# A change to a kernel

A Trainium2 kernel in raw Bass. Each change is traced through the code before it is run; then its result is given, and at the end why.

## The inputs

From the reference program:

~~~python
kernel_name = 'mk_conv_attn_hybrid_d2_conv_nchw256_r2_8558f2'
~~~

The reference program's inputs, by name, type and shape:

~~~text
x: float32 [8, 128, 32, 32]
L0_conv_dw_w: float32 [128, 1, 3, 3]
L0_conv_dw_b: float32 [128]
L0_conv_om_w: float32 [216, 128]
L0_conv_om_b: float32 [216]
L0_conv_vp_w: float32 [128, 128]
L0_conv_vp_b: float32 [128]
L0_conv_op_w: float32 [128, 128]
L1_attn_Wq: float32 [128, 256]
L1_attn_bq: float32 [256]
L1_attn_Wk: float32 [128, 256]
L1_attn_bk: float32 [256]
L1_attn_Wv: float32 [128, 128]
L1_attn_bv: float32 [128]
L1_attn_Wo: float32 [128, 128]
L1_attn_bo: float32 [128]
L1_attn_rel_bias: float32 [8, 65]
L1_attn_ln1_g: float32 [128]
L1_attn_ln1_b: float32 [128]
L1_attn_W_lin: float32 [128, 128]
L1_attn_b_lin: float32 [128]
L1_attn_ln2_g: float32 [128]
L1_attn_ln2_b: float32 [128]
L1_ffn_Wr: float32 [128, 8]
L1_ffn_br: float32 [8]
L1_ffn_ln_g: float32 [8, 128]
L1_ffn_ln_b: float32 [8, 128]
L1_ffn_W1: float32 [8, 128, 512]
L1_ffn_b1: float32 [8, 512]
L1_ffn_W2: float32 [8, 512, 128]
L1_ffn_b2: float32 [8, 128]
~~~

## The kernel

This version passes the check below. Parts that the changes do not touch are left out, as marked.

~~~python
from contextlib import ExitStack
import concourse.bass as bass
from concourse import mybir
ALU = mybir.AluOpType
ACT = mybir.ActivationFunctionType
AX = mybir.AxisListType
F32 = mybir.dt.float32
I32 = mybir.dt.int32
BF16 = mybir.dt.bfloat16
U32 = mybir.dt.uint32
P = 128
IMAGES, SIDE = 8, 32
PIX = SIDE * SIDE
TOK = IMAGES * PIX
CH = 512
HALF = SIDE // 2
NCH = TOK // CH
TPC = CH // P
GROUPS, CG, K = 8, 16, 9
GK = GROUPS * K
WIN5 = 25
# ... lines 22 to 31 left out
BLOCKS = 2 * TOK // P + EXPERTS
# ... lines 33 to 38 left out
def sb(nc, st, name, shape, dt=F32):
    return st.enter_context(nc.sbuf_tensor(name, shape, dt))
def ps(nc, st, name, shape=(P, CH), dt=F32):
    return st.enter_context(nc.psum_tensor(name, list(shape), dt))
def sem(nc, st, name):
    return st.enter_context(nc.semaphore(name))
def front(nc, d, X, VP, OM, flag):
    with ExitStack() as st:
# ... lines 47 to 49 left out
        omT = sb(nc, st, "f_omT", [P, 3 * GK])
        omb = sb(nc, st, "f_omb", [P, 3 * GK])
# ... lines 52 to 99 left out
        with nc.Block() as block:
# ... lines 101 to 139 left out
            def _(dve):
                dve.wait_ge(w_in, 16 * 8)
                for k in range(PT):
                    dve.tensor_scalar(diag[k][:], ident[:], dww[:, k:k + 1], None, ALU.mult).then_inc(shaped, 1)
                dve.tensor_copy(dwbb[:], dwb[:].to_broadcast([P, P])).then_inc(shaped, 1)
# ... lines 145 to 155 left out
                dve.tensor_tensor(dev[:], mv[:, :, 0], p_stat[:, 0:8], ALU.subtract).then_inc(stat, 1)
                dve.tensor_copy(gmean[:], p_stat[:, 0:8]).then_inc(folded, 1)
                dve.wait_ge(stat, 2)
                dve.tensor_tensor(var[:], dev[:], dev[:], ALU.mult).then_inc(folded, 1)
# ... lines 160 to 164 left out
                dve.scalar_tensor_tensor(nb[:], gmean[:], -1.0, rs[:], ALU.mult, ALU.mult).then_inc(stat, 1)
                dve.wait_ge(biased, 1)
                dve.tensor_tensor(omb[:], omb[:], p_val[1][:, 0:3 * GK], ALU.add).then_inc(folded, 1)
                def taps(n, j):
# ... lines 169 to 171 left out
                    for k in range(PT, K):
                        for h in range(2):
# ... lines 174 to 179 left out
                                dve.wait_ge(tap_done, n * TD + 2 * (k - PT - 1) + h + 1)
                                before = out
                            dve.scalar_tensor_tensor(out, src, dww[:, k:k + 1], before, ALU.mult, ALU.add)\
                               .then_inc(tap_done, 1)
                def offsets(n, j):
                    for q in range(4):
                        dve.wait_ge(om_done, n * 4 + q + 1)
                        dve.tensor_tensor(
                            OM[:, bass.ds(n * 8 + 2 * q, 2), :],
                            p_om[q][:, 0:6 * GK].rearrange("p (t c) -> p t c", t=2),
                            omb[:].rearrange("p (t c) -> p t c", t=1).to_broadcast([P, 2, 3 * GK]),
                            ALU.add).then_inc(om_out, 1)
                    dve.wait_ge(om_out, n * 4 + 4)
                    dve.tensor_reduce(fmax[:, bass.ds(n, 1)], OM[:, bass.ds(n * 8, 8), 0:2 * GK],
                                      AX.XY, ALU.max, apply_absolute_value=True).then_inc(folded, 1)
                def image(n, j):
                    taps(n, j)
                    if not isinstance(n, int) or n:
                        offsets(n - 1, 1 - j)
                images(dve, image)
                offsets(IMAGES - 1, 1)
                dve.wait_ge(folded, 2 * IMAGES + 3)
                dve.tensor_reduce(fone[:], fmax[:], AX.X, ALU.max).then_inc(stat, 1)
                dve.wait_ge(avg, 3)
                dve.tensor_reduce(ftop[:], p_stat[0:1, 0:P], AX.X, ALU.max).then_inc(stat, 1)
                dve.wait_ge(stat, 7)
                dve.tensor_scalar(flag[:], ftop[:], 1.0, None, ALU.is_gt).then_inc(stat, 1)
            @block.tensor
            def _(pe):
                pe.wait_ge(w_in, 16 * 8)
                pe.wait_ge(shaped, PT + 1)
                pe.matmul(p_val[1][:, 0:3 * GK], dwbb[:], omT[:], start=True, stop=True).then_inc(biased, 1)
                pe.wait_ge(stat, 1)
                pe.matmul(p_stat[:, 0:8], g4[:], mv[:, :, 0], start=True, stop=True).then_inc(avg, 1)
                pe.wait_ge(stat, 3)
                pe.matmul(p_stat[:, 8:16], g4[:], var[:], start=True, stop=True).then_inc(avg, 1)
                pe.wait_ge(folded, IMAGES + 3)
                pe.wait_ge(rooted, 1)
                def offsets(n, j):
                    if not isinstance(n, int) or n:
                        pe.wait_ge(om_out, n * 4)
                    for q in range(4):
                        pe.wait_ge(tap_done, n * TD + (TD - 1 + q // 2))
                        for t in range(2):
                            last = pe.matmul(p_om[q][:, t * 3 * GK:(t + 1) * 3 * GK],
                                             omin[j][:, (2 * q + t) * P:(2 * q + t + 1) * P], omT[:],
                                             start=True, stop=True)
                        last.then_inc(om_done, 1)
                def image(n, j):
                    pe.wait_ge(normed, n + 1)
                    if not isinstance(n, int) or n:
                        pe.wait_ge(val_out, n * 2)
                    for h in range(2):
                        pe.matmul(p_val[h][:], vpT[:],
                                  xnp[j][:, 1 + h * HALF:1 + (h + 1) * HALF, 1:1 + SIDE],
                                  start=True, stop=True).then_inc(val_done, 1)
                    for h in range(2):
                        if not isinstance(n, int) or n:
                            pe.wait_ge(tap_done, n * TD - TD + h + 1)
                        for k in range(PT):
                            last = pe.matmul(p_dw[h][:], diag[k][:],
                                             xnp[j][:, k // 3 + h * HALF:k // 3 + (h + 1) * HALF,
                                                    k % 3:k % 3 + SIDE],
                                             start=(k == 0), stop=(k == PT - 1))
                        last.then_inc(dw_done, 1)
                    if not isinstance(n, int) or n:
                        offsets(n - 1, 1 - j)
                images(pe, image)
                offsets(IMAGES - 1, 1)
                pe.wait_ge(stat, 6)
                pe.transpose(p_stat[0:1, 0:P], fone[:], ident[:]).then_inc(avg, 1)
def sample_fast(nc, d, X, VP, OM):
    ROWS = 3 * GROUPS * 5
    pool_taps = (1, 5, 8, 12, 15, 19, 22)
    dve_taps = [t for t in range(WIN5) if t not in pool_taps]
    TAPS = dict(a=dve_taps[1::2], b=dve_taps[0::2], c=pool_taps)
    kind = {t: k for k in TAPS for t in TAPS[k]}
    NA, NBT, NC = (len(TAPS[k]) for k in "abc")
    ND = NA + NBT
    LAGS = dict(a=4, c=7)
# ... lines 260 to 265 stand in the diff
        opT = sb(nc, st, "s_opT", [P, P])
        zero = sb(nc, st, "s_zero", [P, 1])
# ... lines 268 to 274 stand in the diff
        prod_b = [sb(nc, st, f"s_pb{i}", [P, CH]) for i in range(3)]
        prod_c = [sb(nc, st, f"s_pc{i}", [P, CH]) for i in range(2)]
        wide = [sb(nc, st, f"s_wide{i}", [P, CH]) for i in range(2)]
        acc = [sb(nc, st, f"s_acc{j}", [P, CH]) for j in range(2)]
        NB = 4
# ... lines 280 to 286 stand in the diff
            return p_bc[bank_of["turn", r]][:].bitcast(BF16).rearrange("p (q w) -> p q w", q=2)
        w_in = sem(nc, st, "s_w_in")
        zeroed = sem(nc, st, "s_zeroed")
        cast = sem(nc, st, "s_cast")
# ... lines 291 to 296 stand in the diff
        mid = sem(nc, st, "s_mid")
        low = sem(nc, st, "s_low")
        turned = sem(nc, st, "s_turned")
        stored = sem(nc, st, "s_stored")
        bc = sem(nc, st, "s_bc")
        mul = sem(nc, st, "s_mul")
        widened = sem(nc, st, "s_widened")
        mul_c = sem(nc, st, "s_mul_c")
        summed = sem(nc, st, "s_summed")
        sum_a = sem(nc, st, "s_sum_a")
# ... lines 307 to 313 stand in the diff
            chunk(0, 0, 0)
            chunk(1, 1, 0)
            with eng.Fori(1, IMAGES - 1) as n:
                chunk(n * 2, 0, n)
                chunk(n * 2 + 1, 1, n)
            chunk(NCH - 2, 0, IMAGES - 1)
            chunk(NCH - 1, 1, IMAGES - 1)
        def window(n, h, t):
            y, x = t // 5, t % 5
            return VP[:, bass.ds(n, 1), h * HALF + y:h * HALF + y + HALF, x:x + SIDE] \
                .rearrange("p o a b -> p (o a) b")
        with nc.Block() as block:
            @block.sync
            def _(sp):
                sp.dma_start(prod_a[0][:, 0:P], d["c_ident"]).then_inc(w_in, 16)
                sp.dma_start(opT[:], d["op_wT"]).then_inc(w_in, 16)
                sp.dma_start(PR[0:ROWS].rearrange("p a b t k -> p (a b t k)")[:, 0:5 * P],
                             d["c_select"].rearrange("r b c -> r (b c)")).then_inc(w_in, 16)
            @block.gpsimd
            def _(pool):
                nc.gpsimd.memset(zero[:], 0.0).then_inc(zeroed, 1)
                def chunk(c, j, n):
                    for t in range(WIN5):
                        if kind[t] == "b" and t != TAPS["b"][0]:
                            b = TAPS["b"].index(t)
                            pool.wait_ge(mul, c * ND + dve_taps.index(t) + 1)
                            if b == 1:
                                if not known(c) or c >= 2:
                                    pool.wait_ge(outp, c - 1)
                                before = prod_b[0][:]
                            else:
                                pool.wait_ge(summed, c * (NBT - 1) + b - 1)
                                before = acc[j][:]
                            nc.gpsimd.tensor_tensor(acc[j][:], before, prod_b[b % 3][:], ALU.add)\
                              .then_inc(summed, 1)
                        if kind[t] == "c":
                            i = TAPS["c"].index(t)
                            k = (j * NC + i) % 2
                            pool.wait_ge(widened, c * NC + i + 1)
                            if not known(c) or c * NC + i >= 2:
                                pool.wait_ge(sum_c, c * NC + i - 1)
                            nc.gpsimd.tensor_tensor(
                                prod_c[k][:].rearrange("p (a b) -> p a b", a=HALF),
                                wide[k][:].rearrange("p (a b) -> p a b", a=HALF),
                                window(n, j, t), ALU.mult).then_inc(mul_c, 1)
                chunks(pool, chunk)
            @block.scalar
            def _(act):
                act.wait_ge(w_in, 48)
                act.wait_ge(zeroed, 1)
                act.activation(ident[:], prod_a[0][:, 0:P], ACT.Copy)\
                   .then_inc(cast, 1)
                act.activation(sel[:].rearrange("p b c -> p (b c)"),
                               PR[0:ROWS].rearrange("p a b t k -> p (a b t k)")[:, 0:5 * P], ACT.Copy)\
                   .then_inc(cast, 1)
                def factors(c):
                    off = OM[:, bass.ds(c * TPC, TPC), 0:2 * GK].rearrange("p t (a k) -> p a t k", a=2)
                    if not known(c) or c:
                        act.wait_ge(step, c * STEPS)
                    act.activation(fac[:, :, 1], off, ACT.Abs).then_inc(sized, 1)
                    act.activation(fac[:, :, 0], off, ACT.Relu, scale=-1.0)
# ... lines 375 to 395 stand in the diff
                        act.wait_ge(bc, (c - 1) * WIN5)
                    act.wait_ge(turned, c * 3 + r + 1)
                    q, w = 2 * r, min(2, 5 - 2 * r)
                    act.activation(AT[j][:, q:q + w], turns(r)[0:ROWS, 0:w], ACT.Copy).then_inc(stored, 1)
                def chunk(c, j, n):
                    for t in range(WIN5):
                        ahead = not known(c) or c + 1 < NCH
                        if ahead and t == 0:
                            take_high(c + 1)
                        if t == 2 and (not known(c) or c + 2 < NCH):
                            factors(c + 2)
                        if ahead and t == 5:
                            take_mid(c + 1)
                        if ahead and t in STORES:
                            store_rows(c + 1, 1 - j, STORES.index(t))
                        if kind[t] == "c":
                            i = TAPS["c"].index(t)
                            act.wait_ge(bc, c * WIN5 + t + 1)
                            if not known(c) or c * NC + i >= 2:
# ... lines 415 to 431 stand in the diff
                    if k == 0:
                        dve.wait_ge(sized, c * 2 + 2)
# ... lines 434 to 470 stand in the diff
                    if kind[t] == "a":
                        a = TAPS["a"].index(t)
                        out = prod_a[a % 3]
                        if not known(c) or c * NA + a >= 3:
                            dve.wait_ge(sum_a, c * NA + a - 2)
                    else:
                        b = TAPS["b"].index(t)
                        out = prod_b[b % 3]
                        if b >= 3:
                            dve.wait_ge(summed, c * (NBT - 1) + max(b - 3, 1))
                        elif not known(c) or c:
                            dve.wait_ge(summed, c * (NBT - 1) + b - 2)
                    dve.tensor_tensor(out[:].rearrange("p (a b) -> p a b", a=HALF),
                                      p_bc[bank_of["spread", t]][:].rearrange("p (a b) -> p a b", a=HALF),
                                      window(n, h, t), ALU.mult).then_inc(mul, 1)
                def residual(c, j):
                    dve.wait_ge(outp, c + 1)
                    cols = X[:, bass.ds(c * CH, CH)]
                    dve.tensor_tensor(cols, cols, p_out[j][:], ALU.add).then_inc(resid, 1)
                def chunk(c, j, n):
                    for t in range(WIN5):
                        if kind[t] != "c":
                            multiply(c, n, j, t)
                        if not known(c) or c + 1 < NCH:
                            if t == 1:
                                split_rest(c + 1)
                            if t == 5:
                                split_low(c + 1)
                        if (not known(c) or c + 2 < NCH) and 5 <= t < 5 + WEIGHT_STEPS:
                            weights(c + 2, t - 5)
                        if t == TAKE and (not known(c) or c):
                            residual(c - 1, 1 - j)
                dve.wait_ge(cast, 2)
                for k in range(WEIGHT_STEPS):
                    weights(0, k)
                split_rest(0)
                split_low(0)
                for k in range(WEIGHT_STEPS):
                    weights(1, k)
                chunks(dve, chunk)
                residual(NCH - 1, 1)
            @block.tensor
            def _(pe):
                pe.wait_ge(cast, 2)
                def free(c, place):
                    at, chunk = place - NB, c
                    if at < 0:
                        at, chunk = at + len(ORDER), c - 1
                        if known(c) and chunk < 0:
                            return
                    kind_, b = ORDER[at]
                    if kind_ == "turn":
                        if known(c) and chunk + 1 >= NCH:
                            free(chunk, at)
                        else:
                            pe.wait_ge(stored, (chunk + 1) * 3 + b + 1)
                    elif kind[b] == "c":
                        pe.wait_ge(widened, chunk * NC + TAPS["c"].index(b) + 1)
                    else:
                        pe.wait_ge(mul, chunk * ND + dve_taps.index(b) + 1)
                def turn(c, r):
                    if r == 0:
                        pe.wait_ge(low, c + 1)
                    if not known(c) or c:
                        free(c - 1, ORDER.index(("turn", r)))
                    for q in range(2 * r, min(2 * r + 2, 5)):
                        for t in range(TPC):
                            last = pe.transpose(turns(r)[0:ROWS, q % 2, t * P:(t + 1) * P],
                                                parts[:, t, q].rearrange("p a b -> p (a b)"), ident[:])
                    last.then_inc(turned, 1)
                def spread(c, j, t):
                    if t % 10 == 0:
                        pe.wait_ge(stored, 3 if known(c) and c == 0 else c * 3 + t // 10 + 1)
                    free(c, ORDER.index(("spread", t)))
                    pe.matmul(p_bc[bank_of["spread", t]][:], sel[:, t % 5, :], AT[j][:, t // 5, :],
                              start=True, stop=True).then_inc(bc, 1)
                def sum_up(c, j, t):
                    if kind[t] == "a":
                        a = TAPS["a"].index(t)
                        pe.wait_ge(mul, c * ND + dve_taps.index(t) + 1)
                        if a == 0 and (not known(c) or c >= 2):
# ... lines 552 to 554 left out
                    else:
                        i = TAPS["c"].index(t)
# ... lines 557 to 562 left out
                def sums_due(c, j, t):
                    for k in "ac":
                        b = t - LAGS[k]
                        if b < 0 and kind[b + WIN5] == k and (not known(c) or c):
                            sum_up(c - 1, 1 - j, b + WIN5)
                        if 0 <= b < WIN5 and kind[b] == k:
                            sum_up(c, j, b)
                def chunk(c, j, n):
                    for t in range(WIN5):
                        spread(c, j, t)
                        sums_due(c, j, t)
                        if t in ROUNDS and (not known(c) or c + 1 < NCH):
                            turn(c + 1, ROUNDS.index(t))
                        if t == CLOSE and (not known(c) or c):
# ... lines 577 to 580 left out
                for t in range(max(LAGS.values())):
                    for k in "ac":
                        b = t + WIN5 - LAGS[k]
                        if b < WIN5 and kind[b] == k:
                            sum_up(NCH - 1, 1, b)
                close(NCH - 1, 1)
def sample_general(nc, d, X, VP, OM, flag):
    TPI = PIX // P
    with ExitStack() as st:
# ... lines 590 to 593 left out
        kern = sb(nc, st, "g_kern", [P, 2, GK])
        pos = sb(nc, st, "g_pos", [P, 2, GK])
        W = [sb(nc, st, f"g_W{a}", [P, GK, SIDE]) for a in range(2)]
# ... lines 597 to 601 left out
        S = sb(nc, st, "g_S", [P, P])
# ... lines 603 to 611 left out
        step = sem(nc, st, "g_step")
# ... lines 613 to 624 left out
        with nc.Block() as block:
# ... lines 626 to 636 left out
            def _(dve):
                far = dve.value_load(flag[0:1, 0:1])
                with dve.If(far > 0):
                    dve.wait_ge(w_in, 16 * (IMAGES + 5))
                    with dve.Fori(0, IMAGES) as n:
# ... lines 642 to 645 left out
                        with dve.Fori(0, TPI) as t:
                            c = n * TPI + t
                            for a in range(2):
                                dve.scalar_tensor_tensor(
                                    pos[:, a], OM[:, bass.ds(c, 1), a * GK:(a + 1) * GK]
                                    .rearrange("p o k -> p (o k)"), pix[:, bass.ds(t, 1), a]
                                    , kern[:, a], ALU.add, ALU.add).then_inc(step, 1)
                            dve.wait_ge(step, c * 2 + 2)
                            for a in range(2):
                                dve.tensor_tensor(
                                    W[a][:], pos[:, a].rearrange("p (k o) -> p k o", o=1)
                                    .to_broadcast([P, GK, SIDE]),
                                    line[:].rearrange("p (o s) -> p o s", o=1).to_broadcast([P, GK, SIDE]),
                                    ALU.subtract).then_inc(dist, 1)
                            dve.wait_ge(tent, c * 2 + 2)
                            dve.tensor_tensor(
                                W[0][:], W[0][:], OM[:, bass.ds(c, 1), 2 * GK:3 * GK]
                                .rearrange("p o k -> p k o").to_broadcast([P, GK, SIDE]),
                                ALU.mult).then_inc(part, 1)
                            with dve.Fori(0, GROUPS) as g:
                                cg = c * GROUPS + g
                                dve.wait_ge(turned, cg * 2)
                                for k in range(K):
                                    wy = W[0][:, bass.ds(g * K + k, 1), :].rearrange("p o s -> p s o")\
                                        .to_broadcast([P, SIDE, SIDE])
                                    wx = W[1][:, bass.ds(g * K + k, 1), :].to_broadcast([P, SIDE, SIDE])
                                    dve.wait_ge(part, (c + 1) + cg * 17 + max(2 * k - 1, 0))
                                    out = AG[:].rearrange("p (a b) -> p a b", a=SIDE) if k == 0 else outer[:]
                                    dve.tensor_tensor(out, wy, wx, ALU.mult).then_inc(part, 1)
# ... lines 675 to 680 left out
                            dve.wait_ge(applied, c * GROUPS + GROUPS)
# ... lines 682 to 689 left out
            def _(act):
                far = act.value_load(flag[0:1, 0:1])
                with act.If(far > 0):
                    with act.Fori(0, IMAGES) as n:
                        for h in range(2):
                            act.wait_ge(vturn, n + 1)
                            act.activation(VT[:, h * 4:h * 4 + 4].rearrange("p m c -> p (m c)"), p_tr[h][:],
                                           ACT.Copy).then_inc(vout, 1)
                        with act.Fori(0, TPI) as t:
                            c = n * TPI + t
                            for a in range(2):
                                act.wait_ge(dist, c * 2 + a + 1)
                                act.activation(W[a][:], W[a][:], ACT.Abs).then_inc(moved, 1)
                                act.wait_ge(moved, c * (2 + 2 * GROUPS) + a + 1)
                                act.activation(W[a][:], W[a][:], ACT.Relu, bias=1.0, scale=-1.0)\
                                   .then_inc(tent, 1)
                            with act.Fori(0, GROUPS) as g:
                                cg = c * GROUPS + g
                                act.wait_ge(applied, cg)
                                for h in range(2):
                                    act.wait_ge(turned, cg * 2 + h + 1)
                                    act.activation(AGT[:, h * 4:h * 4 + 4].rearrange("p m c -> p (m c)"),
                                                   p_tr[h][:], ACT.Copy).then_inc(moved, 1)
                act.nop()
            @block.tensor
            def _(pe):
                far = pe.value_load(flag[0:1, 0:1])
                with pe.If(far > 0):
                    pe.wait_ge(w_in, 16 * (IMAGES + 5))
                    with pe.Fori(0, IMAGES) as n:
                        pe.wait_ge(image, n + 1)
                        pe.wait_ge(moved, n * (TPI * (2 + 2 * GROUPS)))
# ... lines 722 to 725 left out
                        with pe.Fori(0, TPI) as t:
                            c = n * TPI + t
                            with pe.Fori(0, GROUPS) as g:
                                cg = c * GROUPS + g
# ... lines 730 to 737 left out
                                pe.wait_ge(moved, c * (2 + 2 * GROUPS) + 2 + 2 * g + 2)
# ... lines 739 to 757 left out
def within(c):
    return not isinstance(c, int) or 0 <= c < NCH
# ... lines 760 to 767 left out
def token_norm(nc, d, X, XA, const):
    LAGS = 1
    with ExitStack() as st:
# ... lines 771 to 781 left out
        with nc.Block() as block:
# ... lines 783 to 792 left out
            def _(pe):
                pe.wait_ge(w_in, 48)
                def step(s, k, h):
# ... lines 796 to 804 left out
                skewed(pe, NCH, LAGS, step, 4, 4)
            @block.scalar
            def _(act):
                act.preload_act_table_set("natural_log_exp_and_others")
                act.wait_ge(cleared, 3)
                def step(s, k, h):
# ... lines 811 to 821 left out
                skewed(act, NCH, LAGS, step, 4, 4)
            @block.vector
            def _(dve):
                with dve.Fori(0, NCH // 4) as i:
                    for k in range(4):
# ... lines 827 to 829 left out
                        dve.tensor_tensor(XA[:, bass.ds(i * 2 + k // 2, 1), off:off + CH]
                                          .rearrange("p o w -> p (o w)"), p_c[k][:], sq[k][:],
                                          ALU.mult).then_inc(written, 1)
def attention(nc, d, XA, const):
# ... lines 834 to 842 left out
    with ExitStack() as st:
# ... lines 844 to 891 left out
        def plan(s):
            known = isinstance(s, int)
            ahead, keys, out = not known or s + 1 < NS, not known or s + 2 < NS, not known or s > 0
# ... lines 895 to 904 left out
        def numbered(s, unit=None):
# ... lines 906 to 910 left out
            elif isinstance(s, int) and s == 0:
# ... lines 912 to 939 left out
        with nc.Block() as block:
# ... lines 941 to 974 left out
            def _(pe):
                pe.wait_ge(w_in, 16 * NW)
                pe.wait_ge(cleared, 6)
                def product(item, number, bank, need, img=None):
# ... lines 979 to 988 left out
                    elif kind == "v":
# ... lines 990 to 1000 left out
                def scores(t, place, u, lead):
                    j, kj, hf = place % 2, (place // 2) % 2, place % 2
# ... lines 1003 to 1026 left out
                def mix(t, place, u):
                    j = place % 2
# ... lines 1029 to 1049 left out
                def body(s, place, n=None):
                    loop = n is not None
                    known = isinstance(s, int)
                    if loop:
                        img = dict(q=(n + (place % 2), (place + 1) % 2), k=(n + 1, place % 2))
                    for u in range(US):
                        t = s * US + u
                        if not known or t + 1 < NU:
                            nxt = (u + 1) // US
                            lead = None
                            if nxt:
                                _, dn, an = start(s)
                                lead = (an + 2, dn + (2 if not known or s + 2 < NS else 0))
                            scores(t + 1, (place + nxt) % 4, (u + 1) % US, lead)
                        if not known or t >= 2:
                            turn_out(t - 2, u)
                        due = numbered(s, u)
                        def make(x):
                            if loop:
                                product(*x, img=dict(img, ring=(place + 1) % 2))
# ... lines 1070 to 1076 left out
                        if not known or t >= 1:
                            if u == 1:
                                pe.wait_ge(dve_took, start(s)[1])
                            mix(t - 1, place if u else (place - 1) % 4, (u - 1) % US)
# ... lines 1081 to 1089 left out
            def _(act):
# ... lines 1091 to 1102 left out
                def copy_pt(t, u):
# ... lines 1104 to 1106 left out
                    act.activation(PT[u % 2][:, NT // 2:, :], p_t[0:QW, 1], ACT.Copy).then_inc(pt_act, 1)
                def copy_out(t, place, u):
                    act.wait_ge(oturned, t + 1)
                    act.activation(OT[place % 2][:, u * P:(u + 1) * P],
                                   p_o[:, HEADS * VW:HEADS * VW + P], ACT.Copy).then_inc(ostored, 1)
# ... lines 1112 to 1115 left out
                def body(s, place, n=None):
                    known = isinstance(s, int)
                    for u in range(US):
                        t = s * US + u
                        if not known or t >= 2:
                            copy_out(t - 2, place if u >= 2 else (place - 1) % 4, (u - 2) % US)
                        for x in numbered(s, u):
                            if x[0][1] == "q":
                                take(*x, (place + 1) % 2)
                        if not known or t + 1 < NU:
# ... lines 1126 to 1131 left out
            def _(dve):
# ... lines 1133 to 1137 left out
                def take(item, number, bank, need, ring, kj, kh, n, h):
# ... lines 1139 to 1144 left out
                    elif kind == "v":
                        dve.tensor_tensor(V[ring][:, m * UB:(m + 1) * UB, :, 0:DV],
                                          p_m[bank][0:QW].rearrange("p (b h w) -> p b h w", b=UB, h=HEADS),
                                          bv[0:QW].rearrange("p (o h w) -> p o h w", o=1, h=HEADS)
                                          .to_broadcast([QW, UB, HEADS, DV]), ALU.add).then_inc(dve_took, 1)
# ... lines 1150 to 1154 left out
                def soft(t, place, u):
                    which = 0 if (place % 2, u) == (0, 0) else 2 if (place % 2, u) == (1, US - 1) else 1
# ... lines 1157 to 1159 left out
                    dve.scalar_tensor_tensor(
                        E[u % 2][:].rearrange("p (r h) w -> p r (h w)", h=2),
                        p_s[:, :, 0:2 * QW], float(DK) ** -0.5,
                        bias[which][:].rearrange("p r h w -> p r (h w)"), ALU.mult, ALU.add)\
# ... lines 1164 to 1172 left out
                def scale(t, u):
# ... lines 1174 to 1179 left out
                    dve.tensor_tensor(O[u % 2][:].rearrange("p (h w) -> p h w", h=HEADS), po[:, :, 0:DV],
                                      rsum[:, u % 2, :].rearrange("p (h o) -> p h o", o=1)
                                      .to_broadcast([P, HEADS, DV]), ALU.mult).then_inc(scaled, 1)
# ... lines 1183 to 1189 left out
                def body(s, place, n=None):
                    known = isinstance(s, int)
                    n_ = s // 2 if known else n
                    for u in range(US):
                        t = s * US + u
                        if not known or t + 1 < NU:
                            soft(t + 1, (place + (u + 1) // US) % 4, (u + 1) % US)
                        for x in numbered(s, u):
                            if x[0][1] != "q":
                                take(*x, (place + 1) % 2, (place // 2 + 1) % 2, place % 2,
                                     n_ if place % 2 else n_ - 1, (place + 1) % 2)
                        copy_pt(t, u)
                        if not known or t >= 1:
                            scale(t - 1, u - 1)
                        if u == US - 1 and (not known or s + 2 < NS):
                            stage(s + 2, place % 2, n_ + 1, place % 2)
# ... lines 1206 to 1209 left out
def feed_forward(nc, d, X, XA, const):
    LAGS = 4
    with ExitStack() as st:
# ... lines 1213 to 1236 left out
        with nc.Block() as block:
# ... lines 1238 to 1242 left out
            def _(pe):
# ... lines 1244 to 1246 left out
                def step(s, k, h):
# ... lines 1248 to 1280 left out
                skewed(pe, NCH, LAGS, step, 2, LAGS + 2)
            @block.scalar
            def _(act):
# ... lines 1284 to 1295 left out
                def step(s, k, h):
# ... lines 1297 to 1312 left out
                skewed(act, NCH, LAGS, step, 2, LAGS + 2)
            @block.vector
            def _(dve):
# ... lines 1316 to 1318 left out
                def step(s, k, h):
                    c = s - 4
                    if within(c):
                        dve.wait_ge(inverted[1], c * 2 + 2)
                        dve.scalar_tensor_tensor(z[k][:], p_c2[k][:], g2, sq2[k][:], ALU.mult, ALU.mult)\
# ... lines 1324 to 1333 left out
                    if within(c):
# ... lines 1335 to 1337 left out
                        dve.scalar_tensor_tensor(xs[1 - k][:], p_c1[1 - k][:], g1, sq1[1 - k][:],
                                                 ALU.mult, ALU.mult).then_inc(scaled[0], 1)
                skewed(dve, NCH, LAGS, step, 2, LAGS + 2)
def dispatch(nc, d, X, const, ew, table, slots):
    NT = 2 * TPC
    GRP = IMAGES
    NR = 23
    with ExitStack() as st:
# ... lines 1346 to 1363 left out
        LT = sb(nc, st, "m_LT", [P, NT, EXPERTS])
# ... lines 1365 to 1415 left out
        with nc.Block() as block:
# ... lines 1417 to 1461 left out
            def _(pe):
                def front(g):
# ... lines 1464 to 1466 left out
                    for q in range(2):
                        for t in range(TPC):
                            last = pe.transpose(p_t[h][q][:, t * P:(t + 1) * P], tile(g, q * TPC + t), ident[:])
# ... lines 1470 to 1499 left out
            def _(act):
                act.preload_act_table_set("natural_log_exp_and_others")
                act.wait_ge(cleared, 6)
                for g in range(GRP):
# ... lines 1504 to 1511 left out
                    for c in range(2):
# ... lines 1513 to 1515 left out
                        for t in range(NT):
                            ins = act.activation(pay[c][h][:, t, 0:P],
                                                 p_t[h][t // TPC][:, t % TPC * P:(t % TPC + 1) * P], ACT.Identity,
                                                 bias=nb[h][:, t:t + 1], scale=inv[h][:, 1, t:t + 1])
                        ins.then_inc(paid, 1)
            @block.vector
            def _(dve):
# ... lines 1523 to 1525 left out
                def note(g):
                    h, n = g % 2, g * 3
                    for q in range(2):
                        dve.wait_ge(turned, g * 2 + q + 1)
                        for t in range(TPC):
                            ins = dve.bn_stats(stats[h][:, q * TPC + t, 0, :], p_t[h][q][:, t * P:(t + 1) * P])
                    ins.then_inc(noted, 1)
                    dve.wait_ge(noted, n + 1)
                    for t in range(NT):
                        ins = dve.bn_aggr(mv[h][:, t, :], stats[h][:, t, :, :])
                    ins.then_inc(noted, 1)
                    dve.wait_ge(noted, n + 2)
                    dve.tensor_scalar(spread[h][:, 0], mv[h][:, :, 1], EPS, None, ALU.add)
                    dve.tensor_scalar(spread[h][:, 1], mv[h][:, :, 1], 1.0 + EPS, EPS * EPS, ALU.mult, ALU.add)\
                       .then_inc(noted, 1)
                def choose(g):
                    h, r = g % 2, g * NR
                    dve.wait_ge(rooted, g + 1)
                    dve.scalar_tensor_tensor(nb[h][:], mv[h][:, :, 0], -1.0, inv[h][:, 1], ALU.mult, ALU.mult)\
                       .then_inc(shifted, 1)
                    dve.wait_ge(judged, g + 1)
                    dve.tensor_tensor(LT[:], p_r[h][:, 0:COUNTS].rearrange("p (t e) -> p t e", t=NT),
                                      inv[h][:, 0].rearrange("p (t o) -> p t o", o=1)
                                      .to_broadcast([P, NT, EXPERTS]), ALU.mult).then_inc(route, 1)
                    dve.wait_ge(route, r + 1)
                    dve.tensor_tensor(LT[:], LT[:], br[:].rearrange("p (o e) -> p o e", o=1)
                                      .to_broadcast([P, NT, EXPERTS]), ALU.add).then_inc(route, 1)
                    dve.wait_ge(route, r + 2)
                    for t in range(NT):
                        ins = dve.max(top[:, t, :], LT[:, t, :])
                    ins.then_inc(route, 1)
                    dve.wait_ge(route, r + 3)
                    dve.tensor_tensor(dif[:], top[:, :, 1], top[:, :, 0], ALU.subtract).then_inc(tops, 1)
                    for t in range(NT):
                        ins = dve.max_index(idx[:, t, :], top[:, t, :], LT[:, t, :])
                    ins.then_inc(route, 1)
# ... lines 1562 to 1564 left out
                    numb = num[:].rearrange("p (o e) -> p o e", o=1).to_broadcast([P, NT, EXPERTS])
                    for c in range(2):
                        dve.tensor_tensor(hot[:, c], numb, fidx[:, :, c:c + 1].to_broadcast([P, NT, EXPERTS]),
# ... lines 1568 to 1570 left out
                def place_rows(g):
# ... lines 1572 to 1588 left out
                    dve.tensor_tensor(at[:], src[:], cnt[:, 1], ALU.subtract).then_inc(route, 1)
                    dve.tensor_tensor(base_row[:], total[:], region[:], ALU.add).then_inc(route, 1)
                    dve.wait_ge(route, r + 16)
                    dve.tensor_tensor(at[:], at[:], base_row[:].rearrange("p (o e) -> p o e", o=1)
                                      .to_broadcast([P, NT, EXPERTS]), ALU.add).then_inc(route, 1)
# ... lines 1594 to 1596 left out
                    for c in range(2):
                        dve.wait_ge(route, r + 19 + 2 * c)
                        dve.tensor_tensor(wpos[:], at[:], hot[:, c], ALU.mult).then_inc(route, 1)
# ... lines 1600 to 1607 left out
                    dve.tensor_tensor(pay[1][h][:, :, P + 1:P + 2], sm[:].rearrange("p (t o) -> p t o", o=1),
                                      ex[:].rearrange("p (t o) -> p t o", o=1), ALU.mult).then_inc(labelled, 1)
# ... lines 1610 to 1626 left out
                dve.tensor_scalar(rtab[:], blk[:], float(P), None, ALU.mult).then_inc(route, 1)
                dve.wait_ge(route, base + 6)
                dve.tensor_scalar(nblk[:, 2, :], nblk[:, 0, :], -float(P), float(REGION), ALU.mult, ALU.add)
# ... lines 1630 to 1635 left out
                for e in range(EXPERTS):
# ... lines 1637 to 1640 left out
                    dve.scalar_tensor_tensor(rtab[:], past[:], nblk[:, 2, e:e + 1], rtab[:], ALU.mult, ALU.add)\
# ... lines 1642 to 1648 left out
                for e in range(EXPERTS):
                    dve.tensor_scalar(ew.w1[:, e, :], ew.w1[:, e, :], ew.lng[:, e:e + 1], None, ALU.mult)\
# ... lines 1651 to 1662 left out
def experts(nc, const, ew, table, slots, picks):
    with ExitStack() as st:
# ... lines 1665 to 1686 left out
        with nc.Block() as block:
# ... lines 1688 to 1716 left out
            def _(pe):
# ... lines 1718 to 1737 left out
                def step(s, j, i, lo=0, hi=BLOCKS):
# ... lines 1739 to 1743 left out
                for s in range(NBX):
                    step(s, s, 0)
                with pe.Fori(1, BLOCKS // NBX) as i:
                    for j in range(NBX):
                        step(i * NBX + j, j, i)
                for s in range(BLOCKS, BLOCKS + 2):
                    step(s, s % NBX, 0, hi=0)
            @block.scalar
            def _(act):
                def scale_out(b, j):
                    act.wait_ge(biased, b + 1)
                    act.activation(yw[j][:], yb[j][:], ACT.Copy, scale=rows[j][:, P + 1:P + 2])\
                       .then_inc(weighted, 1)
                def gelus(b, j):
                    e = act.value_load(table[0:1, 1, bass.ds(b, 1)], min_val=0, max_val=EXPERTS - 1)
                    act.wait_ge(up, b + 1)
                    for q in range(HC):
                        ins = act.activation(hT[j % 2][:, q, :], p_h[j % 2][:, q * P:(q + 1) * P], ACT.Gelu,
                                             bias=b1[:, bass.ds(e, 1), q:q + 1].rearrange("p o h -> p (o h)"))
                    ins.then_inc(gelu, 1)
                def step(s, j):
# ... lines 1765 to 1768 left out
                for s in range(NBX):
                    step(s, s)
                with act.Fori(1, BLOCKS // NBX) as i:
                    for j in range(NBX):
                        step(i * NBX + j, j)
                for s in range(BLOCKS, BLOCKS + 2):
                    step(s, s % NBX)
            @block.vector
            def _(dve):
# ... lines 1778 to 1791 left out
                def step(s, j):
# ... lines 1793 to 1795 left out
                for s in range(NBX):
                    step(s, s)
                with dve.Fori(1, BLOCKS // NBX) as i:
                    for j in range(NBX):
                        step(i * NBX + j, j)
                for s in range(BLOCKS, BLOCKS + 2):
                    step(s, s % NBX)
def combine(nc, const, ew, X, picks, out):
    NB = 3
    with ExitStack() as st:
        y = [[sb(nc, st, f"c_y{c}{j}", [P, TPC, P]) for j in range(NB)] for c in range(2)]
# ... lines 1807 to 1812 left out
        with nc.Block() as block:
            @block.sync
            def _(sp):
                for c in range(NCH):
# ... lines 1817 to 1823 left out
            def _(dve):
                for c in range(NCH + 1):
                    if c < NCH:
# ... lines 1827 to 1837 left out
            def _(pe):
                for c in range(NCH):
# ... lines 1840 to 1843 left out
                    for t in range(TPC):
# ... lines 1845 to 1847 left out
            def _(act):
                for c in range(NCH):
# ... lines 1850 to 1852 left out
                for j in range(NB):
                    act.wait_ge(stored[j], base + 16 * len(range(j, NCH, NB)))
def program(nc, d, out, dbg=None):
    with ExitStack() as st:
        X = sb(nc, st, "X", [P, TOK])
        with ExitStack() as st1:
            VP = sb(nc, st1, "VP", [P, IMAGES, PAD5, PAD5])
            OM = sb(nc, st1, "OM", [P, TOK // P, 3 * GK])
# ... lines 1861 to 1867 left out
        with ExitStack() as st1:
# ... lines 1869 to 1879 left out
            if dbg: dbg("mid", dict(X=X, table=table))
            experts(nc, const, ew, table, slots, picks)
            combine(nc, const, ew, X, picks, out)
def arrays_of(inp):
# ... lines 1884 to 1889 left out
    om = g("L0_conv_om_w").reshape(GROUPS, 3 * K, P)
    ob = g("L0_conv_om_b").reshape(GROUPS, 3 * K)
    parts = [slice(0, 2 * K, 2), slice(1, 2 * K, 2), slice(2 * K, 3 * K)]
    n["om_wT"] = np.ascontiguousarray(np.concatenate([om[:, s].reshape(GK, P) for s in parts]).T)
    n["om_b"] = np.concatenate([ob[:, s].reshape(GK) for s in parts])
# ... lines 1895 to 1899 left out
    sel = np.zeros((3, GROUPS, 5, 5, P), np.float32)
    for g_ in range(GROUPS):
        for b in range(5):
            sel[:, g_, b, b, g_ * CG:(g_ + 1) * CG] = 1
    n["c_select"] = sel.reshape(3 * GROUPS * 5, 5, P)
# ... lines 1905 to 1926 left out
    n["c_dest"] = (np.arange(TOK, dtype=np.int32).reshape(NCH // 2, 2 * TPC, P).transpose(2, 0, 1)[:, :, None]
# ... lines 1928 to 1935 left out
    point = np.tile(np.arange(K), GROUPS)
    kern = np.stack([point // 3 - 1, point % 3 - 1]).astype(np.float32)
    n["c_kernel"] = np.broadcast_to(kern, (P, 2, GK)).copy()
# ... lines 1939 to 1951 left out
~~~

## The check

Each version is built for the chip and then run in the instruction-level simulator with its race detector on. The run must end, and the outputs must be finite and agree with the reference within bounds. A version can fail by a data race, a semaphore race, a deadlock, NaN or inf, wrong values, a read of memory that it has not written, or a refusal by the build. The simulator fills memory that was never written with NaN and refuses most reads of bytes that still belong to an earlier tile.

## Change 1, to the kernel above

~~~diff
--- before.py
+++ after.py
@@ -260,6 +260,7 @@
     CLOSE, TAKE = 11, 14
     ROUNDS = (8, 12, 16)
     STORES = (10, 14, 18)
+    PLACES = (5, 6, 7, 8)
     with ExitStack() as st:
         ident = sb(nc, st, "s_ident", [P, P], BF16)
         sel = sb(nc, st, "s_sel", [ROWS, 5, P], BF16)
@@ -268,7 +269,7 @@
         MY = sb(nc, st, "s_MY", [P, 3, TPC, GK])
         PR = sb(nc, st, "s_PR", [P, 3, 3, TPC, GK])
         fac = sb(nc, st, "s_fac", [P, 2, 3, TPC, GK])
-        rest = sb(nc, st, "s_rest", [P, TPC, 5, GROUPS * 5])
+        rest = sb(nc, st, "s_rest", [P, 5, TPC, GROUPS * 5])
         parts = sb(nc, st, "s_parts", [P, TPC, 5, 3, GROUPS * 5], BF16)
         AT = [sb(nc, st, f"s_AT{j}", [ROWS, 5, CH], BF16) for j in range(2)]
         prod_a = [sb(nc, st, f"s_pa{i}", [P, CH]) for i in range(3)]
@@ -280,7 +281,10 @@
         ORDER = [x for u in range(WIN5) for x in [("spread", u)] + ([("turn", ROUNDS.index(u))] if u in ROUNDS else [])]
         bank_of = {x: i % NB for i, x in enumerate(ORDER)}
         p_A = ps(nc, st, "s_A", (P, 2 * CH))
-        A = p_A[:, 0:TPC * GROUPS * WIN5].rearrange("p (t g w) -> p t g w", t=TPC, g=GROUPS)
+        NA_ = TPC * GROUPS * WIN5
+        A = p_A[:, 0:NA_].rearrange("p (a u b) -> p a u b", a=5, b=5)
+        A_rows = p_A[:, 0:NA_].rearrange("p (a t w) -> p a t w", a=5, t=TPC)
+        cols_ = p_A[:, NA_:NA_ + 3 * GK].rearrange("p (q k) -> p q k", q=3)
         p_bc = [ps(nc, st, f"s_pbc{i}") for i in range(NB)]
         p_out = [ps(nc, st, f"s_pout{j}") for j in range(2)]
         def turns(r):
@@ -291,6 +295,7 @@
         cleared = sem(nc, st, "s_cleared")
         step = sem(nc, st, "s_step")
         sized = sem(nc, st, "s_sized")
+        placed = sem(nc, st, "s_placed")
         coef = sem(nc, st, "s_coef")
         high = sem(nc, st, "s_high")
         left = sem(nc, st, "s_left")
@@ -307,7 +312,7 @@
         sum_c = sem(nc, st, "s_sum_c")
         outp = sem(nc, st, "s_outp")
         resid = sem(nc, st, "s_resid")
-        STEPS = 2
+        STEPS = 1 + TPC
         def known(c):
             return isinstance(c, int)
         def chunks(eng, chunk):
@@ -375,21 +380,23 @@
                     act.activation(fac[:, :, 2], off, ACT.Relu)
                     act.wait_ge(sized, c * 2 + 1)
                     act.activation(fac[:, :, 1], fac[:, :, 1], ACT.Copy, scale=-1.0, bias=1.0).then_inc(sized, 1)
+                def place(c, t):
+                    if t:
+                        act.wait_ge(step, c * STEPS + t + 1)
+                    act.activation(cols_, fac[:, 1, :, t], ACT.Copy).then_inc(placed, 1)
                 def take_high(c):
                     act.wait_ge(coef, c * 9 + 9)
                     if not known(c) or c:
                         act.wait_ge(turned, c * 3)
-                    for t in range(TPC):
-                        act.activation(parts[:, t, :, 0].rearrange("p q (g b) -> p q g b", b=5),
-                                       A[:, t].rearrange("p g (q b) -> p q g b", b=5),
-                                       ACT.Copy).then_inc(high, 1)
+                    act.activation(parts[:, :, :, 0].rearrange("p t a w -> p a t w"), A_rows, ACT.Copy)\
+                       .then_inc(high, 1)
                 def clear():
-                    act.activation(p_A[:, 0:TPC * GROUPS * WIN5],
-                                   zero[:].to_broadcast([P, TPC * GROUPS * WIN5]), ACT.Copy)\
+                    act.activation(p_A[:, 0:NA_], zero[:].to_broadcast([P, NA_]), ACT.Copy)\
                        .then_inc(cleared, 1)
                 def take_mid(c):
-                    act.wait_ge(left, c * TPC + TPC)
-                    act.activation(parts[:, :, :, 1], rest[:], ACT.Copy).then_inc(mid, 1)
+                    act.wait_ge(left, c + 1)
+                    act.activation(parts[:, :, :, 1].rearrange("p t a w -> p a t w"), rest[:], ACT.Copy)\
+                       .then_inc(mid, 1)
                     clear()
                 def store_rows(c, j, r):
                     if r == 0 and (not known(c) or c >= 2):
@@ -415,17 +422,23 @@
                                 act.wait_ge(mul_c, c * NC + i - 1)
                             act.activation(wide[(j * NC + i) % 2][:], p_bc[bank_of["spread", t]][:], ACT.Copy)\
                                .then_inc(widened, 1)
+                        if t in PLACES and (not known(c) or c + 2 < NCH):
+                            place(c + 2, PLACES.index(t))
                 factors(0)
+                clear()
+                for b in range(TPC):
+                    place(0, b)
                 factors(1)
-                clear()
                 take_high(0)
                 take_mid(0)
+                place(1, 0)
                 for r in range(3):
                     store_rows(0, 0, r)
+                    place(1, r + 1)
                 chunks(act, chunk)
             @block.vector
             def _(dve):
-                WEIGHT_STEPS = 13
+                WEIGHT_STEPS = 1 + TPC + 9
                 def weights(c, k):
                     m = OM[:, bass.ds(c * TPC, TPC), 2 * GK:3 * GK]
                     b = c * STEPS
@@ -434,37 +447,35 @@
                         dve.tensor_tensor(MY[:], fac[:, 0],
                                           m.rearrange("p (o t) k -> p o t k", o=1).to_broadcast([P, 3, TPC, GK]),
                                           ALU.mult).then_inc(step, 1)
-                    elif k < 4:
+                    elif k < STEPS:
                         if k == 1:
                             dve.wait_ge(step, b + 1)
-                        q = k - 1
-                        ins = dve.tensor_tensor(
-                            PR[:, q].rearrange("p r t k -> p r (t k)"), MY[:].rearrange("p r t k -> p r (t k)"),
-                            fac[:, 1, q].rearrange("p (o t) k -> p o (t k)", o=1).to_broadcast([P, 3, TPC * GK]),
-                            ALU.mult)
-                        if q == 2:
-                            ins.then_inc(step, 1)
+                        s = k - 1
+                        dve.wait_ge(placed, c * TPC + s + 1)
+                        dve.tensor_tensor(
+                            PR[:, :, :, s],
+                            MY[:, :, s].rearrange("p (o r) k -> p o r k", o=1).to_broadcast([P, 3, 3, GK]),
+                            cols_.rearrange("p q (o k) -> p q o k", o=1).to_broadcast([P, 3, 3, GK]),
+                            ALU.mult).then_inc(step, 1)
                     else:
-                        i = k - 4
+                        i = k - STEPS
                         q, r = i // 3, i % 3
-                        v = A.rearrange("p t g (a b) -> p (t g) a b", a=5)[:, :, r:r + 3, q:q + 3]
-                        w = PR[:, q, r].rearrange("p t (g a b) -> p (t g) a b", a=3, b=3)
+                        v = A[:, r:r + 3, :, q:q + 3]
+                        w = PR[:, q, r].rearrange("p t k -> p (t k)").rearrange("p (u a b) -> p a u b", a=3, b=3)
                         if i:
                             dve.wait_ge(coef, c * 9 + i)
                         else:
-                            dve.wait_ge(step, b + 2)
+                            dve.wait_ge(step, b + STEPS)
                             dve.wait_ge(cleared, c + 1)
                         dve.tensor_tensor(v, v, w, ALU.add).then_inc(coef, 1)
                 def split_rest(c):
-                    dve.wait_ge(high, c * TPC + TPC)
-                    for t in range(TPC):
-                        dve.tensor_tensor(rest[:, t].rearrange("p q (g b) -> p q g b", b=5),
-                                          A[:, t].rearrange("p g (q b) -> p q g b", b=5),
-                                          parts[:, t, :, 0].rearrange("p q (g b) -> p q g b", b=5),
-                                          ALU.subtract).then_inc(left, 1)
+                    dve.wait_ge(high, c + 1)
+                    dve.tensor_tensor(rest[:], A_rows, parts[:, :, :, 0].rearrange("p t a w -> p a t w"),
+                                      ALU.subtract).then_inc(left, 1)
                 def split_low(c):
                     dve.wait_ge(mid, c + 1)
-                    dve.tensor_tensor(parts[:, :, :, 2], rest[:], parts[:, :, :, 1], ALU.subtract)\
+                    dve.tensor_tensor(parts[:, :, :, 2].rearrange("p t a w -> p a t w"), rest[:],
+                                      parts[:, :, :, 1].rearrange("p t a w -> p a t w"), ALU.subtract)\
                        .then_inc(low, 1)
                 def multiply(c, n, h, t):
                     dve.wait_ge(bc, c * WIN5 + t + 1)
~~~

### Trace

1. Hunks in order.
- `PLACES = (5, 6, 7, 8)`: new tap indices for ScalarE.
- `rest` becomes [P, 5, TPC, 40], the same bytes as before.
- `A` is relaid as (a, u, b) over 800 columns of `p_A`. `A_rows` is a second view, and `cols_` takes the next 3 × 72 = 216 columns.
- New semaphore `placed`. `STEPS` goes from 2 to 5.
- ScalarE: new `place`, with `take_high`, `clear` and `take_mid` rewritten. `high` and `left` now count 1 per chunk.
- ScalarE schedule: `place(c + 2, ...)` at t = 5..8, and a reordered prologue.
- VectorE: 14 weight steps, products now per token tile through `cols_`, and `split_rest` made a single instruction.

2. Shapes. `p_A` has 1024 fp32 columns, two banks; 800 + 216 = 1016 fits. 800 = 5·32·5 for `A` and 5·4·40 for `A_rows`. With u = (t g) and w = (g b), column a·160 + t·40 + g·5 + b is the same in both. `v = A[:, r:r + 3, :, q:q + 3]` is [P, 3, 32, 3], and `w` is (u a b) turned to a, u, b with 288 = 32·9. The views agree.

3. Product values. `PR[:, :, :, s]` is [P, 3, 3, 72], indexed q, r, k. `MY[:, :, s]` broadcasts over q and `cols_` over r, so the value is MY[r,s,k]·fac[1,q,s,k], what the old loop formed. `rest[:]` minus `parts` uses a, t, w on every operand. No value fault arises from layout.

4. Operand legality. VectorE takes one PSUM tensor in each instruction: `cols_` with `MY`, `v` with `w`, `A_rows` with bf16 `parts`. The Trainium skill's PSUM page allows at most one PSUM tensor input, and fp32 writes to PSUM by ScalarE. Patterns have at most three free dims. All legal by what is printed.

5. Counts. `take_high` now increments `high` once, and `split_rest` waits `c + 1`. `left` is incremented once, and `take_mid` waits `c + 1`. `step` gets 1 from k = 0 and 4 from k = 1..4, so 5 per chunk; `factors(c)` waits `c * STEPS`, and the first addition waits `b + STEPS`. `placed` gets 4 per chunk against `c * TPC + s + 1`. `cleared` is 1 from the prologue's `clear()` and 2 after `take_mid(0)`; `weights(1, 5)` waits 2. All agree.

6. Does ScalarE writing `cols_` meet VectorE in the second bank of `p_A`? Steady trip c = 4: `place(6, 0)` follows `take_mid(5)`, which waited `left >= 6`, so `split_rest(5)` has finished with the bank. VectorE next touches `p_A` in `weights(6, 1)`, after `placed >= 25`. `place(6, 1)` waits `step >= 32`, which is k = 1 finished (30 + 2). `place(6, 3)` waits 34, k = 3 finished. The additions begin after `step >= 35`, hence after the last placed copy was read. `take_high(6)` waits `coef >= 63`. The bank alternates cleanly, and the same waits settle overwriting `cols_`.

7. Can the new handshake lock? Prologue: `place(0, 1)` waits step 2, given by `weights(0, 1)`, which needs only `placed` 1. `factors(1)` waits 5, given by `weights(0, 4)`. `take_high(0)` waits coef 9, then `split_rest(0)`, `take_mid(0)`, `split_low(0)`, then `place(1, 0)` feeds `weights(1, 1)`. In the loop, `place(c + 2, 1)` at ScalarE t = 6 needs VectorE's t = 6 step; that VectorE step needs spreads up to 6, whose banks were freed by earlier taps. At t = 8 the widening precedes `place(c + 2, 3)`, so the spread banks and GpSimd's additions are not held behind it. The last issue is for c + 2 = 15, guarded alike on both engines. The PE prologue is partly unseen, but printed waits show no cycle.

8. Reuse of `PR`, `MY` and `fac`. `PR` of chunk 6 is rewritten after `placed` 25, behind `left`, `high` and the last `coef` of chunk 5. `MY` is rewritten after `sized`, and `factors(6)` waited `step >= 30`, so all readers of chunk 5 are finished; those VectorE reads waited on all four `placed` counts, so ScalarE's own reads of the old `fac` are finished too. These close.

9. What orders `place`'s read of `fac` after its write? The read is `act.activation(cols_, fac[:, 1, :, t], ACT.Copy)`. The writers are ScalarE's: `fac[:, :, 0]` and `fac[:, :, 2]` by Relu, and `fac[:, :, 1]` by the Copy that raises `sized` to c·2 + 2. For t = 1, 2, 3 the `step` wait covers it: `step >= c * STEPS + 2` follows `weights(c, 0)`, which waited `sized >= c * 2 + 2`.

10. For t = 0, `if t:` skips the wait. Prologue: `factors(0)`, then `clear()`, then `place(0, 0)`. Only `sized >= 1` has been waited on, which is the Abs; the second `sized` increment is never waited on by ScalarE before the read. `clear()` touches only `p_A` and `zero` and carries no wait. So `place(0, 0)` reads `fac[:, 1, 1, 0]`, written by the final Copy, and both Relu slices, with only queue order between.

11. Could other waits carry it later? For chunk 1: `factors(1)`, `take_high(0)` waiting coef 9, `take_mid(0)` waiting left 1, `place(1, 0)`. VectorE reaches both before `weights(1, 0)`, its first wait on `sized >= 4`, but its `left` 1 follows `high` 1, which `take_high(0)` raises after `factors(1)`, so chunk 1 is covered. For chunk 6 at c = 4: `factors(6)` at t = 2, then `left >= 6` from VectorE t = 1 and `bc >= 106` for the t = 5 widening; VectorE waits `sized >= 14` only at its t = 5, after `split_low(5)`. Neither semaphore follows from that `sized`. The gap repeats for chunk 2 and every later one.

12. Is queue order enough on one engine? The Trainium skill's VectorE page says a same-engine read after write needs a semaphore, and measured a stale ScalarE accumulator output taken as the next instruction's scale. It also says one intervening VectorE instruction removed the staleness there; that is a timing result, not an ordering. This kernel itself puts `act.wait_ge(sized, c * 2 + 1)` between Abs and Copy on the same `fac` slice, and `moved` waits between ScalarE's Abs and Relu. The read in `place(0, 0)` lacks its counterpart, and nothing printed supplies it.

13. Weighing. Layout, values, counts, bank alternation and progress hold. The one fault is the unwaited ScalarE read of `fac` in `place(c, 0)`, met first at `place(0, 0)`, near the start of the phase and on every schedule. The forecast is a data race on `fac`. What remains uncertain is whether the detector accepts ScalarE's queue order as ordering.

Verdict before the run: it fails with a data race (chance of passing: 20 in 100).

### Result

The version failed with a data race.

~~~text
RaceCondition: Single-core race (core 0)
READ(s_fac) without proper synchronization with prior op WRITE(s_fac) which is Activation instruction #32, but this READ is only synchronized with Activation instructions through #29.
Prior Instruction I-1231 : ACT Activation wait:S[s_sized]>=1 out=[dt.float32@s_fac_set+288:[[1728, 128], [864, 2], [1, 288]]] in=[dt.float32@s_fac_set+288:[[1728, 128], [864, 2], [1, 288]], 1, -1, 0] func=ActivationFunctionType.Copy  update:S[s_sized]++1
Current Instruction I-1233 : ACT Activation out=[dt.float32@s_A_set+800:[[1024, 128], [1, 216]]] in=[dt.float32@s_fac_set+864:[[1728, 128], [288, 3], [1, 72]], 0, 1, 0] func=ActivationFunctionType.Copy  update:S[s_placed]++1
~~~

## Trying a fix

Step 10 of the trace found this fault. The prior I-1231 is the Copy on `fac[:, :, 1]` in `factors(0)`; the current I-1233 is `place(0, 0)`, writing `cols_` at offset 800. ScalarE must wait for the second `sized` increment, c * 2 + 2, before the read.

~~~diff
--- before.py
+++ after.py
@@ -384,4 +384,6 @@
                     if t:
                         act.wait_ge(step, c * STEPS + t + 1)
+                    else:
+                        act.wait_ge(sized, c * 2 + 2)
                     act.activation(cols_, fac[:, 1, :, t], ACT.Copy).then_inc(placed, 1)
                 def take_high(c):
~~~

At every `place(c, 0)` ScalarE has already issued `factors(c)` and nothing of `factors(c + 1)`, so `sized` reaches exactly c * 2 + 2 without help from another engine: no lock and no early pass. The wait also covers both Relu slices, issued before that Copy. Waits for t = 1 to 3 stay. The recounted `step`, `placed`, `high`, `left` and `cleared` totals agree; a second race hidden by this early one is the remaining risk. Chance of passing: 86 in 100.

The patched version passed the check.

The patched version passed, so the run confirms the missing wait as the fault and shows no race hidden behind it; it was not run on a chip. The patch cures the fault and keeps all of change 1. The added wait is on ScalarE's own last write of `fac`, already issued at that point, so it adds no dependence on another engine's progress beyond what `factors(c)` already had. No other printed line needs the same repair.

## Why change 1 failed

The rule, from the message and in line with the VectorE page's same-engine read-after-write warning in the Trainium skill: between compute instructions of ScalarE, or of VectorE, issue order is not completion. Before change 1 only VectorE's `MY` and `PR` products read the finished `fac`, behind `dve.wait_ge(sized, c * 2 + 2)`; ScalarE's one read, the Copy over the Abs result, had its own `sized` wait. Harm on a chip is unclear, since `clear()` stands between in the prologue.

The trace in hindsight. Steps 9 to 12 decided it: the `if t:` gap, `sized` waited only to 1, and no other semaphore carrying the final Copy to the read. Step 13's open doubt, whether the detector takes ScalarE's queue order as ordering, is settled: it does not. Step 7 rested partly on an unseen PE prologue and said so.

To carry over. When a change makes an engine read a buffer that the same engine wrote, and earlier only another engine read its finished values, check that every branch of the new read comes after an explicit drain or waits on the last writer's semaphore, on that of a later compute instruction of the same engine, or on one raised only after another engine has waited on either, as the `step` waits for t = 1 to 3 do, the first trip included.
